# A change to a kernel

A Trainium2 kernel in Tile for eight cores. Each change is traced through the code before it is run; then its result is given, and at the end why.

## The inputs

From the reference program:

~~~python
kernel_name = 'mk_prb_d1_jaxref_r4_d312bd'
~~~

The reference program's inputs, by name, type and shape, before any split over the cores:

~~~text
L0_attn_x: bfloat16 [8, 1024, 256]
L0_attn_Wq: bfloat16 [256, 256]
L0_attn_Wk: bfloat16 [256, 256]
L0_attn_Wv: bfloat16 [256, 256]
L0_attn_Wo: bfloat16 [256, 256]
L0_ffn_col_emb: bfloat16 [16, 256]
L0_ffn_gate_w1: bfloat16 [256, 128]
L0_ffn_gate_b1: bfloat16 [128]
L0_ffn_gate_w2: bfloat16 [128, 16]
L0_ffn_gate_b2: bfloat16 [16]
L0_ffn_W_cols: bfloat16 [16, 256, 64]
L0_ffn_b_cols: bfloat16 [16, 64]
L0_ffn_proj_w: bfloat16 [1024, 256]
L0_ffn_proj_b: bfloat16 [256]
L0_ffn_ln_g: bfloat16 [256]
L0_ffn_ln_b: bfloat16 [256]
~~~

## The kernel

This version passes the check below.

~~~python
import numpy as np
import concourse.bass as bass
from concourse import mybir
from concourse.libnrt import (
    PhysicalAddress,
    get_dma_mask_from_physical,
    logical_to_physical_core_id,
)
BF = mybir.dt.bfloat16
F32 = mybir.dt.float32
F16 = mybir.dt.float16
AF = mybir.ActivationFunctionType
OP = mybir.AluOpType
AX = mybir.AxisListType
ET = mybir.EngineType
SHIFT = 40.0
SUM_LO = 1e-32
SUM_HI = 1e35
def input_shard_spec():
    return {"L0_attn_x": (("core_a", "core_b", "hbm"), None, None)}
def _rope_tables():
    inv = 1.0 / 10000.0 ** (np.arange(0, 16, 2, dtype=np.float64) / 16)
    ang = np.outer(np.arange(1024, dtype=np.float64), inv)
    full = np.concatenate([ang, ang], axis=1).T
    full = np.tile(full, (8, 1))
    return np.stack([np.cos(full), np.sin(full)], axis=1).astype(np.float16)
def _ident_rot():
    import ml_dtypes
    m = np.zeros((128, 256), np.float32)
    m[:, :128] = np.eye(128)
    for p in range(128):
        i = p % 16
        if i < 8:
            m[p + 8, 128 + p] = -1.0
        else:
            m[p - 8, 128 + p] = 1.0
    return m.astype(ml_dtypes.bfloat16)
def _masks():
    m = np.zeros((128, 10), np.float32)
    for p in range(128):
        m[p, (p // 16) % 2] = 1.0
        m[p, 2 + p // 16] = 1.0
    return m
def _steps():
    steps = []
    for g in range(2):
        for m in range(2):
            for kb in range(6):
                steps.append(("A", 2 * g + m, [(0, g, m, 1, kb, max(4, kb), 8 - max(4, kb))]))
            steps.append(("A", 2 * g + m, [(0, g, m, 1, 6, 6, 2), (256, g, m, 1, 7, 7, 1)]))
    for g in range(2):
        for m in range(2):
            steps.append(("B", 4 + g, [(0, g, m, 1, 0, 2, 2), (256, g, m, 1, 1, 2, 2)]))
            steps.append(("B", 4 + g, [(0, g, m, 1, 2, 2, 2), (256, g, m, 1, 3, 3, 1)]))
    steps.append(("D", 6, [(0, 0, 0, 2, 0, 0, 1), (256, 1, 0, 2, 0, 0, 1)]))
    for g in range(2):
        steps.append(("C", 7, [(0, g, 0, 2, 0, 1, 1), (256, g, 0, 2, 1, 1, 1)]))
    return steps
def kernel(tc, ins, outs):
    nc = tc.nc
    out = outs[0]
    I = {k[3:]: v for k, v in ins.items()}
    x = I["attn_x"]
    cs_d = nc.inline_tensor(_rope_tables())
    ir_d = nc.inline_tensor(_ident_rot())
    mk_d = nc.inline_tensor(_masks())
    with (
        tc.sbuf_pool(name="cst", bufs=1) as P1,
        tc.sbuf_pool(name="wk", bufs=3) as P2,
        tc.sbuf_pool(name="pp", bufs=8) as PP,
        tc.psum_pool(name="big", bufs=3) as PB,
        tc.psum_pool(name="av", bufs=1) as PA,
        tc.psum_pool(name="misc", bufs=1) as PM,
    ):
        def sb(shape, dt, name):
            return P1.tile(shape, dt, name=name)
        xs = sb([128, 8, 256], BF, "xs")
        xv = x[0].rearrange("(t p) d -> p t d", p=128)
        ir = sb([128, 256], BF, "ir")
        W = {n: sb([128, 2, 256], BF, n) for n in ("Wq", "Wk", "Wv", "Wo")}
        Wc = sb([128, 2, 16, 64], BF, "Wc")
        wcv = I["ffn_W_cols"][:, :, :].rearrange("c (k p) n -> k p c n", p=128)
        gw1 = sb([128, 2, 128], BF, "gw1")
        b1 = sb([128, 1], BF, "b1")
        bc8 = sb([8, 128], BF, "bc8")
        cs = sb([128, 2, 1024], F16, "cs")
        mk = sb([128, 10], F32, "mk")
        gw2 = sb([128, 16], BF, "gw2")
        ce = sb([16, 256], BF, "ce")
        gb2 = sb([128, 16], BF, "gb2")
        pw = sb([128, 8, 256], BF, "pw")
        bcs = {n: sb([128, 256], BF, n) for n in ("proj_b", "ln_g", "ln_b")}
        def kp(n):
            return I[n][:, :].rearrange("(k p) d -> p k d", p=128)
        nc.sync.dma_start(out=xs[:, 0:4, :], in_=xv[:, 0:4, :])
        nc.sync.dma_start(out=xs[:, 4:8, :], in_=xv[:, 4:8, :])
        nc.gpsimd.dma_start(out=ir[:], in_=ir_d[:, :])
        nc.sync.dma_start(out=W["Wk"][:], in_=kp("attn_Wk"))
        nc.gpsimd.dma_start(out=ce[:], in_=I["ffn_col_emb"][:, :])
        nc.gpsimd.dma_start(out=bc8[:], in_=I["ffn_b_cols"][:, :].rearrange("(j c) n -> j (c n)", c=2))
        nc.gpsimd.dma_start(out=b1[:], in_=I["ffn_gate_b1"][:].unsqueeze(1))
        nc.gpsimd.dma_start(out=mk[:], in_=mk_d[:, :])
        nc.sync.dma_start(out=W["Wq"][:], in_=kp("attn_Wq"))
        nc.sync.dma_start(out=gw1[:], in_=kp("ffn_gate_w1"))
        nc.sync.dma_start(out=Wc[:, 0], in_=wcv[0])
        nc.sync.dma_start(out=Wc[:, 1], in_=wcv[1])
        nc.sync.dma_start(out=cs[:], in_=cs_d[:, :, :])
        nc.sync.dma_start(out=W["Wv"][:], in_=kp("attn_Wv"))
        nc.sync.dma_start(out=W["Wo"][:], in_=kp("attn_Wo"))
        nc.sync.dma_start(out=gw2[:], in_=I["ffn_gate_w2"][:, :])
        nc.sync.dma_start(out=gb2[:], in_=I["ffn_gate_b2"][:].partition_broadcast(128))
        nc.sync.dma_start(out=pw[:], in_=I["ffn_proj_w"][:, :].rearrange("(j p) d -> p j d", p=128))
        for n in ("proj_b", "ln_g", "ln_b"):
            nc.sync.dma_start(out=bcs[n][:], in_=I["ffn_" + n][:].partition_broadcast(128))
        ident = ir[:, 0:128]
        eps = sb([128, 1], F32, "eps")
        nc.vector.memset(eps[:], 1e-5)
        wz = sb([128, 512], BF, "wz")
        nc.vector.memset(wz[:], 0.0)
        va = sb([128, 8, 16, 17], BF, "va")
        nc.gpsimd.memset(va[:, :, :, 16:17], 1.0)
        rank16 = sb([128, 16], F32, "rank16")
        nc.gpsimd.iota(rank16[:], pattern=[[-1, 16]], base=16, channel_multiplier=0, allow_small_or_imprecise_dtypes=True)
        st = sb([128, 8, 6], F32, "st")
        mv = sb([128, 8, 2], F32, "mv")
        rstd = sb([128, 8], F32, "rstd")
        xn = sb([128, 8, 256], BF, "xn")
        xnT = sb([128, 2, 1024], BF, "xnT")
        WT = {n: sb([128, 2, 2, 2, 128], BF, n + "T") for n in ("Wq", "Wk")}
        bcT = sb([128, 8], F32, "bcT")
        hT = sb([128, 1024], BF, "hT")
        ge = sb([128, 8, 1024], BF, "ge")
        kT = sb([128, 2, 1024], BF, "kT")
        qm = sb([128, 2, 2, 1024], BF, "qm")
        junk = sb([128, 256], F32, "junk")
        sums = sb([128, 2, 2], F32, "sums")
        msq = sb([128, 2], F32, "msq")
        nmr = sb([128, 8], F32, "nmr")
        def act_stats(t):
            i = t - 6
            nc.scalar.activation(junk[:], xs[:, t, :], AF.Square, accum_out=sums[:, 1, i:i + 1])
            nc.scalar.activation(junk[:], xs[:, t, :], AF.Identity, accum_out=sums[:, 0, i:i + 1])
        def norm(t):
            nc.vector.tensor_scalar(xn[:, t, :], xs[:, t, :], mv[:, t, 0:1], rstd[:, t:t + 1], OP.subtract, OP.mult)
        def norm_act(t):
            nc.scalar.activation(xn[:, t, :], xs[:, t, :], AF.Identity, bias=nmr[:, t:t + 1], scale=rstd[:, t:t + 1])
        def xn_tr(hf, pool, tag):
            tp = pool.tile([128, 2, 512], BF, name="tp", tag=tag)
            for t in range(4):
                for k in range(2):
                    nc.tensor.transpose(tp[:, k, t * 128:(t + 1) * 128], xn[:, 4 * hf + t, k * 128:(k + 1) * 128], ident)
            tps.append(tp)
        def xn_cp(hf):
            nc.vector.tensor_copy(out=xnT[:, :, 512 * hf:512 * hf + 512], in_=tps[hf][:])
        tps = []
        wps = {}
        def wt(n):
            ps = PB.tile([128, 2, 2, 256], F32, name="wps", tag="big")
            for ki in range(2):
                for do in range(2):
                    nc.tensor.matmul(ps[:, ki, do, :], W[n][:, do, ki * 128:(ki + 1) * 128], ir[:], start=(do == 0), stop=True, skip_group_check=True)
            wps[n] = ps
        def wt_cp(n, eng):
            dst = WT[n][:].rearrange("p a b c d -> p (a b c d)")
            src = wps[n][:].rearrange("p a b c -> p (a b c)")
            if eng is nc.scalar:
                nc.scalar.activation(dst, src, AF.Copy)
            else:
                nc.vector.tensor_copy(out=dst, in_=src)
        def half_mm(dst, w_of_k, c):
            for k in range(2):
                nc.tensor.matmul(dst, w_of_k(k), xnT[:, k, c * 512:(c + 1) * 512], start=(k == 0), stop=(k == 1))
        def rope(n, g, c0, w=512, pool=PB, tag="big"):
            pa = pool.tile([128, 2, w], F32, name="pa", tag=tag)
            cc = slice(c0, c0 + w)
            for r in range(2):
                for k in range(2):
                    first = k == 0 and (w == 512 or r == 0)
                    nc.tensor.matmul(pa[:, r, :], WT[n][:, k, g, r, :], xnT[:, k, cc], start=first, stop=True, skip_group_check=True)
            t1 = P2.tile([128, 2, w], BF, name="t1", tag="t1")
            nc.vector.tensor_tensor(t1[:], pa[:], cs[:, :, cc], OP.mult)
            if n == "Wk":
                nc.vector.tensor_tensor(kT[:, g, cc], t1[:, 0, :], t1[:, 1, :], OP.add)
            else:
                qr = P2.tile([128, w], BF, name="qr", tag="qr")
                nc.vector.tensor_tensor(qr[:], t1[:, 0, :], t1[:, 1, :], OP.add)
                for m in range(2):
                    nc.vector.tensor_scalar(qm[:, g, m, cc], qr[:], mk[:, m:m + 1], None, OP.mult)
        def rope_q(n, g, quarter):
            rope(n, g, 256 * quarter, 256, PM, "misc")
        def gelu_col(j):
            pc = PB.tile([128, 2, 512], F32, name="pc", tag="big")
            for c in range(2):
                half_mm(pc[:, c, :], lambda k: Wc[:, k, 2 * j:2 * j + 2, :].rearrange("p c n -> p (c n)"), c)
            nc.scalar.activation(ge[:, j, :], pc[:].rearrange("p a b -> p (a b)"), AF.Gelu, bias=bcT[:, j:j + 1])
        f = sb([128, 8, 256], F32, "f")
        xT = sb([128, 2, 1024], BF, "xT")
        chT = sb([128, 2, 2, 16], BF, "chT")
        L = sb([128, 8, 16], F32, "L")
        fs = sb([128, 8], F32, "fs")
        wts = sb([128, 8, 16], BF, "wts")
        wT = sb([16, 1024], BF, "wT")
        wbc = sb([128, 8, 1024], BF, "wbc")
        xpb = sb([128, 8, 256], BF, "xpb")
        xlb = sb([128, 8, 256], BF, "xlb")
        wd = nc.dram_tensor("w_bounce", [16, 1024], BF)
        VOT = sb([128, 2, 2, 256], BF, "VOT")
        sq = sb([16, 256], F32, "sq")
        ss = sb([16, 1], F32, "ss")
        rn = sb([16, 1], F32, "rn")
        c1 = sb([16, 256], F32, "c1")
        sm = sb([16, 1], F32, "sm")
        hi = sb([16, 2, 256], BF, "hi")
        fst = sb([128, 8], F32, "fst")
        def bg_v(t2, pool=PM, tag="misc"):
            pv = pool.tile([128, 2, 256], F32, name="pv", tag=tag)
            for t in range(2):
                tt = 2 * t2 + t
                for k in range(2):
                    nc.tensor.matmul(pv[:, t, :], xnT[:, k, tt * 128:(tt + 1) * 128], VOT[:, 0, k, :], start=(t == 0 and k == 0), stop=True, skip_group_check=True)
            nc.vector.tensor_copy(out=va[:, 2 * t2:2 * t2 + 2, :, 0:16], in_=pv[:].rearrange("p t (h d) -> p t h d", d=16))
        def bg_x(hf, pool=PM, tag="misc"):
            tp = pool.tile([128, 2, 512], BF, name="tp2", tag=tag)
            for t in range(4):
                for k in range(2):
                    nc.tensor.transpose(tp[:, k, t * 128:(t + 1) * 128], xs[:, 4 * hf + t, k * 128:(k + 1) * 128], ident)
            nc.vector.tensor_copy(out=xT[:, :, 512 * hf:512 * hf + 512], in_=tp[:])
        def bg_ce(pool, tag):
            tp = pool.tile([128, 2, 2, 16], BF, name="tpc", tag=tag)
            for k in range(2):
                for a in range(2):
                    nc.tensor.transpose(tp[:, k, a, :], hi[:, a, k * 128:(k + 1) * 128], ident[0:16, 0:16])
            nc.vector.tensor_copy(out=chT[:], in_=tp[:])
        def ce_prep():
            nc.vector.tensor_scalar(rn[:], rn[:], 1e-12, None, OP.max)
            nc.vector.reciprocal(out=rn[:], in_=rn[:])
            nc.vector.tensor_scalar(c1[:], ce[:], rn[:], None, OP.mult)
            nc.vector.tensor_reduce(out=sm[:], in_=c1[:], axis=AX.X, op=OP.add)
            nc.vector.tensor_scalar(sm[:], sm[:], 1.0 / 256, None, OP.mult)
            nc.vector.tensor_scalar(c1[:], c1[:], sm[:], None, OP.subtract)
            nc.vector.tensor_copy(out=hi[:, 0, :], in_=c1[:])
            nc.vector.tensor_tensor(hi[:, 1, :], c1[:], hi[:, 0, :], OP.subtract)
            nc.vector.tensor_tensor(fst[:], fst[:], rstd[:], OP.mult)
            nc.vector.tensor_scalar(fst[:], fst[:], 1e-12, None, OP.max)
            nc.vector.reciprocal(out=fst[:], in_=fst[:])
            nc.vector.tensor_tensor(fs[:], fst[:], rstd[:], OP.mult)
        pro = tc.manual_schedule(engines={ET.PE, ET.Activation, ET.DVE})
        pro.__enter__()
        nc.scalar.preload_act_table_set("sqrt_and_others")
        wp = PB.tile([128, 2, 512], F32, name="wp", tag="big")
        for i in range(8):
            nc.tensor.matmul(wp[:, i % 2, :], wz[:, 0:128], wz[:], start=True, stop=True)
        wt("Wk")
        wt("Wq")
        for t in range(6):
            nc.vector.bn_stats(out=st[:, t, :], in_=xs[:, t, :])
            if t:
                nc.vector.bn_aggr(out=mv[:, t - 1, :], in_=st[:, t - 1, :])
        nc.vector.bn_aggr(out=mv[:, 5, :], in_=st[:, 5, :])
        act_stats(6)
        act_stats(7)
        nc.vector.tensor_scalar(mv[:, 6:8, 0], sums[:, 0, :], 1.0 / 256, None, OP.mult)
        nc.vector.tensor_tensor(msq[:], mv[:, 6:8, 0], mv[:, 6:8, 0], OP.mult)
        nc.vector.scalar_tensor_tensor(mv[:, 6:8, 1], sums[:, 1, :], 1.0 / 256, msq[:], OP.mult, OP.subtract)
        nc.scalar.activation(rstd[:], mv[:, :, 1], AF.Sqrt, bias=eps[:])
        nc.vector.reciprocal(out=rstd[:], in_=rstd[:])
        nc.vector.scalar_tensor_tensor(nmr[:, 6:8], mv[:, 6:8, 0], -1.0, rstd[:, 6:8], OP.mult, OP.mult)
        for t in range(6):
            norm(t)
        for t in range(6, 8):
            nc.gpsimd.tensor_scalar(xn[:, t, :], xs[:, t, :], rstd[:, t:t + 1], nmr[:, t:t + 1], OP.mult, OP.add)
        nc.scalar.activation(fst[:], mv[:, :, 1], AF.Sqrt, scale=256.0)
        nc.scalar.activation(junk[0:16, :], ce[:], AF.Square, accum_out=ss[:])
        nc.scalar.activation(rn[:], ss[:], AF.Sqrt)
        nc.scalar.preload_act_table_set("gelu_and_others")
        for i in range(3):
            nc.tensor.matmul(wp[:, i % 2, :], wz[:, 0:128], wz[:], start=True, stop=True)
        xn_tr(0, PM, "misc")
        xn_cp(0)
        xn_tr(1, PA, "av")
        wt_cp("Wk", nc.scalar)
        xn_cp(1)
        wt_cp("Wq", nc.scalar)
        hps = PB.tile([128, 2, 512], F32, name="hps", tag="big")
        half_mm(hps[:, 0, :], lambda k: gw1[:, k, :], 0)
        half_mm(hps[:, 1, :], lambda k: gw1[:, k, :], 1)
        pt = PM.tile([128, 8], BF, name="pt", tag="misc")
        nc.tensor.transpose(pt[:], bc8[:], ident[0:8, 0:8])
        nc.vector.tensor_copy(out=bcT[:], in_=pt[:])
        nc.scalar.activation(hT[:], hps[:].rearrange("p a b -> p (a b)"), AF.Gelu, bias=b1[:])
        gelu_col(0)
        rope("Wk", 0, 0)
        gelu_col(1)
        rope("Wq", 0, 512)
        ce_prep()
        for j in range(2, 8):
            gelu_col(j)
            if j == 7:
                vo = PM.tile([128, 2, 2, 2, 128], BF, name="vo", tag="misc")
                for a, n in enumerate(("Wv", "Wo")):
                    for ki in range(2):
                        for do in range(2):
                            nc.tensor.transpose(vo[:, a, ki, do, :], W[n][:, do, ki * 128:(ki + 1) * 128], ident)
                nc.vector.tensor_copy(out=VOT[:].rearrange("p a b c -> p (a b c)"), in_=vo[:].rearrange("p a b c d -> p (a b c d)"))
        bg_ce(PA, "av")
        bg_v(0, PA, "av")
        bg_v(1)
        pre = nc.scalar.preload_act_table_set("natural_log_exp_and_others")
        pro.__exit__(None, None, None)
        aft = tc.issue_after(pre.ins)
        aft.__enter__()
        gl = sb([128, 8, 16], F32, "gl")
        mx = sb([128, 8], F32, "mx")
        ex = sb([128, 8, 16], F32, "ex")
        eq = sb([128, 8, 16], F32, "eq")
        mr = sb([128, 8], F32, "mr")
        se = sb([128, 8], F32, "se")
        b3 = lambda a: a.unsqueeze(1).to_broadcast([128, 8, 16])
        b8 = lambda a: a.unsqueeze(2).to_broadcast([128, 8, 16])
        pgs = []
        def gate_a(part):
            if part == 0:
                pgs.append(PM.tile([128, 8, 32], F32, name="pg", tag="misc"))
            pg = pgs[0]
            first = part == 0
            for t in range(4 * part, 4 * part + 4):
                tt = slice(t * 128, (t + 1) * 128)
                nc.tensor.matmul(pg[:, t, 16:32], hT[:, tt], gw2[:], start=first, stop=True, skip_group_check=True)
                first = False
                for k in range(2):
                    for a in range(2):
                        nc.tensor.matmul(pg[:, t, 0:16], xT[:, k, tt], chT[:, k, a, :], start=False, stop=True, skip_group_check=True)
            if part == 0:
                return
            nc.vector.tensor_tensor(gl[:], pg[:, :, 16:32], b3(gb2[:]), OP.add)
            nc.vector.tensor_tensor(L[:], pg[:, :, 0:16], b8(fs[:]), OP.mult)
            nc.vector.tensor_scalar(gl[:], gl[:], -43.0, None, OP.max)
        def gate_a2():
            nc.scalar.activation(gl[:], gl[:], AF.Exp, scale=-1.0)
            nc.scalar.activation(gl[:], gl[:], AF.Ln, bias=1.0)
            nc.scalar.activation(gl[:], gl[:], AF.Exp, scale=-1.0)
        def gate_b():
            nc.vector.tensor_tensor(L[:], L[:], gl[:], OP.add)
            nc.vector.tensor_reduce(out=mx[:], in_=L[:], axis=AX.X, op=OP.max)
            nc.vector.tensor_tensor(L[:], L[:], b8(mx[:]), OP.subtract)
            nc.vector.scalar_tensor_tensor(eq[:], L[:], 0.0, b3(rank16[:]), OP.is_ge, OP.mult)
            nc.vector.tensor_reduce(out=mr[:], in_=eq[:], axis=AX.X, op=OP.max)
            nc.vector.tensor_tensor(eq[:], eq[:], b8(mr[:]), OP.is_ge)
        def gate_b2():
            nc.scalar.activation(ex[:], L[:], AF.Exp)
        def gate_c():
            nc.vector.tensor_reduce(out=se[:], in_=ex[:], axis=AX.X, op=OP.add)
            nc.vector.reciprocal(out=se[:], in_=se[:])
            nc.vector.tensor_tensor(wts[:], eq[:], b8(se[:]), OP.mult)
        def bg_w():
            tp = PM.tile([16, 1024], BF, name="tpw", tag="misc")
            for t in range(8):
                nc.tensor.transpose(tp[:, t * 128:(t + 1) * 128], wts[:, t, :], ident)
            nc.vector.tensor_copy(out=wT[:], in_=tp[:])
            nc.sync.dma_start(out=wd[:, :], in_=wT[:])
            for h in (1, 0):
                ts = slice(512 * h, 512 * h + 512)
                for c2 in range(2):
                    nc.sync.dma_start(
                        out=wbc[64 * c2:64 * c2 + 64, :, ts],
                        in_=wd[:, ts].rearrange("(j c) t -> c j t", c=2)[c2].partition_broadcast(64),
                    )
        def bg_comb(h, q):
            ts = slice(512 * h, 512 * h + 512)
            js = slice(2 * q, 2 * q + 2)
            nc.vector.tensor_tensor(ge[:, js, ts], ge[:, js, ts], wbc[:, js, ts], OP.mult)
        def bg_pre(t):
            nc.gpsimd.tensor_tensor(xpb[:, t, :], xn[:, t, :], bcs["proj_b"][:], OP.add)
            nc.gpsimd.tensor_tensor(xlb[:, t, :], xs[:, t, :], bcs["ln_b"][:], OP.add)
        pys = {}
        def bg_y(t, half):
            if half == 0:
                pys[t] = [PM.tile([128, 256], F32, name="py", tag="misc")]
            py = pys[t][0]
            for j in range(4 * half, 4 * half + 4):
                nc.tensor.matmul(py[:], ge[:, j, t * 128:(t + 1) * 128], pw[:, j, :], start=(j == 0), stop=(j == 7))
            if half == 0:
                return
            y = P2.tile([128, 256], F32, name="y", tag="y")
            nc.vector.tensor_tensor(y[:], py[:], xpb[:, t, :], OP.add)
            s6 = P2.tile([128, 6], F32, name="s6", tag="s6")
            m2 = P2.tile([128, 2], F32, name="m2", tag="m2")
            r2 = P2.tile([128, 1], F32, name="r2", tag="r2")
            nc.vector.bn_stats(out=s6[:], in_=y[:])
            nc.vector.bn_aggr(out=m2[:], in_=s6[:])
            pys[t] = (y, m2, r2)
        def bg_r(t):
            y, m2, r2 = pys[t]
            nc.scalar.activation(r2[:], m2[:, 1:2], AF.Ln, bias=eps[:])
            nc.scalar.activation(r2[:], r2[:], AF.Exp, scale=-0.5)
        def bg_z(t):
            y, m2, r2 = pys[t]
            z = P2.tile([128, 256], BF, name="z", tag="z")
            nc.vector.tensor_scalar(z[:], y[:], m2[:, 0:1], r2[:], OP.subtract, OP.mult)
            nc.vector.tensor_tensor(z[:], z[:], bcs["ln_g"][:], OP.mult)
            nc.vector.tensor_tensor(f[:, t, :], z[:], xlb[:, t, :], OP.add)
        o = sb([128, 8, 256], BF, "o")
        rsum = sb([128, 8, 16], F32, "rsum")
        sm2 = sb([128, 2], F32, "sm2")
        okb = sb([128, 1], BF, "okb")
        one = sb([128, 16], BF, "one")
        nc.vector.memset(one[:], 1.0)
        flag = sb([16, 16], F32, "flag")
        flags = sb([16, 8, 16], F32, "flags")
        bad = sb([1, 1], mybir.dt.int32, "bad")
        steps = _steps()
        BASE = {"A": (4, 4), "B": (2, 2), "C": (1, 1), "D": (0, 1)}
        avt = {}
        Ps = {}
        def do_scores(b):
            _, _, items = steps[b]
            for half in range(2):
                sc = PB.tile([128, 2, 512], F32, name="sc", tag="big")
                P = PP.tile([128, 2, 512], BF, name="P", tag="P")
                Ps[b, half] = (sc, P)
                for n, (off, g, m0, nm, kb, qb0, nqb) in enumerate(items):
                    for c in range(2):
                        i = 2 * half + c
                        pr = slice(32 * i, 32 * i + 32)
                        nc.tensor.matmul(
                            sc[:, c, off:off + 128 * nqb * nm],
                            kT[pr, g, kb * 128:(kb + 1) * 128],
                            qm[pr, g, m0:m0 + nm, qb0 * 128:(qb0 + nqb) * 128],
                            start=(n == 0), stop=True, skip_group_check=True,
                            tile_position=(32 * i, 0),
                        )
            w = max(off + 128 * nqb * nm for (off, g, m0, nm, kb, qb0, nqb) in items)
            for half in range(2):
                sc, P = Ps[b, half]
                nc.scalar.activation(P[:, :, 0:w], sc[:, :, 0:w], AF.Exp, bias=-SHIFT, scale=0.25)
                diag = [it for it in items if it[4] == it[5]]
                if len(diag) == 2 and diag[1][0] == 256 and diag[0][3] == 2:
                    diag = [(0, 0, 0, 4, 0, 0, 1)]
                for (off, g, m0, nm, kb, qb0, nqb) in diag:
                    blk = P[:, :, off:off + 128 * nm].rearrange("p b (h q) -> p b h q", h=nm)
                    nc.gpsimd.affine_select(blk, blk, pattern=[[0, 2], [0, nm], [1, 128]], compare_op=OP.is_ge, fill=0.0, base=0, channel_multiplier=-1)
        def do_av(b, half):
            name, grp, items = steps[b]
            base, nq = BASE[name]
            H = {"A": 4, "B": 8, "C": 16, "D": 16}[name]
            first = half == 0 and (b == 0 or steps[b - 1][1] != grp)
            last = half == 1 and (b == len(steps) - 1 or steps[b + 1][1] != grp)
            if first:
                pool, tag = (PM, "misc") if name == "D" else (PA, "av")
                avt[grp] = pool.tile([128, nq, H, 17], F32, name="avp", tag=tag)
            av = avt[grp]
            P = Ps[b, half][1]
            for (off, g, m0, nm, kb, qb0, nqb) in items:
                for c in range(2):
                    i = 2 * half + c
                    for mm in range(nm):
                        h = 8 * g + 2 * i + m0 + mm
                        for q in range(nqb):
                            c0 = off + 128 * (mm * nqb + q)
                            nc.tensor.matmul(
                                av[:, qb0 + q - base, i if H == 4 else h % H, :],
                                P[:, c, c0:c0 + 128],
                                va[:, kb, h, :],
                                start=first, stop=True, skip_group_check=True,
                            )
                            first = False
            if last:
                g = items[0][1]
                hs = {"A": slice(8 * g + items[0][2], 8 * g + 8, 2), "B": slice(8 * g, 8 * g + 8), "C": slice(0, 16), "D": slice(0, 16)}[name]
                rec = P2.tile([128, nq, H], F32, name="rec", tag="rec")
                rs = rsum[:, base:base + nq, hs]
                nc.vector.tensor_scalar(rs, av[:, :, :, 16], 1e-36, None, OP.max)
                nc.vector.reciprocal(out=rec[:], in_=rs)
                dst = o[:, base:base + nq, :].rearrange("p t (h d) -> p t h d", d=16)[:, :, hs, :]
                nc.vector.tensor_tensor(dst, av[:, :, :, 0:16], rec[:].unsqueeze(3).to_broadcast([128, nq, H, 16]), OP.mult)
        PIECES = {"A0": (4, 5), "A1": (6, 7), "B": (2, 3), "C": (1,), "D": (0,)}
        ovw = out[:, :, :].rearrange("r (t p) d -> p t r d", p=128)
        land = {n: sb([128, 8, len(ts), 256], BF, "land" + n) for n, ts in PIECES.items()}
        resp = {n: sb([128, len(ts), 256], BF, "res" + n) for n, ts in PIECES.items()}
        oTt = {}
        def fin1(n, pool=PM, tag="misc"):
            ts = PIECES[n]
            tp = pool.tile([128, len(ts), 2, 128], BF, name="tpo", tag=tag)
            for i, t in enumerate(ts):
                for k in range(2):
                    nc.tensor.transpose(tp[:, i, k, :], o[:, t, k * 128:(k + 1) * 128], ident)
            oTt[n] = P2.tile([128, len(ts), 2, 128], BF, name="oT", tag="oT")
            nc.vector.tensor_copy(out=oTt[n][:], in_=tp[:])
        def fin2(n, pool=PM, tag="misc"):
            ts = PIECES[n]
            po = pool.tile([128, len(ts), 256], F32, name="po", tag=tag)
            for i in range(len(ts)):
                for k in range(2):
                    nc.tensor.matmul(po[:, i, :], oTt[n][:, i, k, :], VOT[:, 1, k, :], start=(i == 0 and k == 0), stop=True, skip_group_check=True)
            nc.vector.tensor_tensor(resp[n][:], po[:], f[:, ts[0]:ts[-1] + 1, :], OP.add)
        def send(n):
            ts = PIECES[n]
            sem = cc.sems[list(PIECES).index(n)]
            for arm in tc.SwitchCoreId([ET.Pool, ET.SP]):
                rank = arm.logical % 8
                base = arm.logical - rank
                def phys(r):
                    return logical_to_physical_core_id(base + r, arm.node_id_4, trn_type="TRN2")
                def mask(r):
                    return get_dma_mask_from_physical(phys(r), phys(0))
                if rank != 0:
                    pa = PhysicalAddress.from_phys(phys(0), node_id=arm.node_id_4)
                    cc.remote_dma(
                        land[n][:, rank], resp[n][:],
                        remote_sem=sem, pid=pa.pnc, routing_id=pa.rid, dma_engine_mask=mask(rank),
                    )
                else:
                    nc.sync.dma_start(out=ovw[:, ts[0]:ts[-1] + 1, 0, :], in_=resp[n][:])
                    cc.wait_entry_barrier(synchronizes=[land[n][:]])
                    cnt = sum(bin(mask(r)).count("1") for r in range(1, 8))
                    cc.wait_inc(sem, cnt, acquire=[land[n][:]])
                    for i, t in enumerate(ts):
                        nc.sync.dma_start(out=ovw[:, t, 1:8, :], in_=land[n][:, 1:8, i, :])
        def check_sums():
            rf = rsum[:].rearrange("p a b -> p (a b)")
            nc.vector.tensor_reduce(out=sm2[:, 0:1], in_=rf, axis=AX.X, op=OP.min)
            nc.vector.tensor_reduce(out=sm2[:, 1:2], in_=rf, axis=AX.X, op=OP.max)
            nc.vector.tensor_scalar(sm2[:, 0:1], sm2[:, 0:1], SUM_LO, None, OP.is_ge)
            nc.vector.scalar_tensor_tensor(okb[:], sm2[:, 1:2], SUM_HI, sm2[:, 0:1], OP.is_le, OP.mult)
            pf = PB.tile([16, 16], F32, name="pf", tag="big")
            nc.tensor.matmul(pf[:], one[:], okb[:].to_broadcast([128, 16]), start=True, stop=True)
            nc.vector.tensor_copy(out=flag[:], in_=pf[:])
        def share_flag():
            sem = cc.sems[len(PIECES)]
            inc = cc.remote_dma_broadcast_einops(flags[:], flag[:], remote_sem=sem, repeat="R p f -> S p R f")
            cc.wait_inc(sem, inc, acquire=[flags[:]])
        def exact():
            neg = ge[:, 0, :]
            pb = ge[:, 1, :]
            pt2 = ge[:, 2, :].rearrange("p (k q) -> p k q", k=8)
            res = ge[:, 4:6, :].rearrange("p a (t d) -> p (a t) d", d=256)
            with tc.sbuf_pool(name="exact", bufs=1) as PE1:
                key = PE1.tile([128, 1024], F32, name="key")
                nc.gpsimd.iota(key[:], pattern=[[1, 1024]], base=0, channel_multiplier=-1, allow_small_or_imprecise_dtypes=True)
                thr = PE1.tile([128, 1], F32, name="thr")
                nc.vector.memset(thr[:], 0.0)
                with tc.For_i(0, 8, 1) as t:
                    nc.vector.tensor_scalar(neg, key[:], thr[:], -1e30, OP.is_gt, OP.mult)
                    nc.vector.tensor_scalar(thr[:], thr[:], 128.0, None, OP.add)
                    qx = PE1.tile([128, 2, 128], BF, name="qx")
                    nc.vector.tensor_tensor(qx[:], qm[:, :, 0, bass.ds(t * 128, 128)], qm[:, :, 1, bass.ds(t * 128, 128)], OP.add)
                    ot = PE1.tile([128, 256], BF, name="ot")
                    with tc.For_i(0, 2, 1) as g:
                        kg = PE1.tile([128, 1024], BF, name="kg")
                        nc.vector.tensor_copy(out=kg[:], in_=kT[:, bass.ds(g, 1), :].rearrange("p g k -> p (g k)"))
                        with tc.For_i(0, 8, 1) as j:
                            qe = PE1.tile([128, 128], BF, name="qe")
                            nc.vector.tensor_scalar(qe[:], qx[:, bass.ds(g, 1), :].rearrange("p g q -> p (g q)"), mk[:, bass.ds(j + 2, 1)], None, OP.mult)
                            ve = PE1.tile([128, 8, 17], BF, name="ve")
                            nc.vector.tensor_copy(out=ve[:], in_=va[:, :, bass.ds(g * 8 + j, 1), :].rearrange("p k h d -> p k (h d)"))
                            sc = PB.tile([128, 1024], F32, name="xsc", tag="big")
                            for c in range(2):
                                nc.tensor.matmul(sc[:, 512 * c:512 * c + 512], qe[:], kg[:, 512 * c:512 * c + 512], start=True, stop=True)
                            sm = PE1.tile([128, 1024], F32, name="sm")
                            nc.vector.tensor_tensor(sm[:], sc[:], neg, OP.add)
                            m = PE1.tile([128, 1], F32, name="m")
                            nc.vector.tensor_reduce(out=m[:], in_=sm[:], axis=AX.X, op=OP.max)
                            nc.vector.tensor_scalar(m[:], m[:], -0.25, None, OP.mult)
                            nc.scalar.activation(pb, sm[:], AF.Exp, bias=m[:], scale=0.25)
                            tp = PM.tile([128, 8, 128], BF, name="xtp", tag="misc")
                            for kb in range(8):
                                nc.tensor.transpose(tp[:, kb, :], pb[:, 128 * kb:128 * kb + 128], ident)
                            nc.vector.tensor_copy(out=pt2, in_=tp[:])
                            av = PA.tile([128, 17], F32, name="xav", tag="av")
                            for kb in range(8):
                                nc.tensor.matmul(av[:], pt2[:, kb, :], ve[:, kb, :], start=(kb == 0), stop=(kb == 7))
                            nc.vector.reciprocal(out=m[:], in_=av[:, 16:17])
                            nc.vector.tensor_scalar(ot[:, bass.ds(g * 128 + j * 16, 16)], av[:, 0:16], m[:], None, OP.mult)
                    tp2 = PM.tile([128, 2, 128], BF, name="xto", tag="misc")
                    for k in range(2):
                        nc.tensor.transpose(tp2[:, k, :], ot[:, k * 128:(k + 1) * 128], ident)
                    oT2 = PE1.tile([128, 2, 128], BF, name="oT2")
                    nc.vector.tensor_copy(out=oT2[:], in_=tp2[:])
                    po = PA.tile([128, 256], F32, name="xpo", tag="av")
                    for k in range(2):
                        nc.tensor.matmul(po[:], oT2[:, k, :], VOT[:, 1, k, :], start=(k == 0), stop=(k == 1))
                    nc.vector.tensor_tensor(res[:, bass.ds(t, 1), :].rearrange("p t d -> p (t d)"), po[:], f[:, bass.ds(t, 1), :].rearrange("p t d -> p (t d)"), OP.add)
            with tc.collective(replica_groups=[list(range(8))], shared_outs=[land[n][:] for n in PIECES], sems=len(PIECES)) as c2:
                for n, sem in zip(PIECES, c2.sems):
                    ts = PIECES[n]
                    inc = c2.remote_dma_broadcast_einops(
                        land[n][:].rearrange("p r t d -> p r (t d)"), res[:, ts[0]:ts[-1] + 1, :].rearrange("p t d -> p (t d)"),
                        remote_sem=sem, repeat="R p f -> S p R f",
                    )
                    c2.wait_inc(sem, inc, acquire=[land[n][:]])
                    for i, t in enumerate(ts):
                        nc.sync.dma_start(out=ovw[:, t], in_=land[n][:, :, i, :])
        slots = {}
        def at(b, fn, *args):
            slots.setdefault(b, []).append((fn, args))
        at(0, bg_x, 0, PA, "av")
        at(0, rope_q, "Wk", 0, 2)
        at(1, rope_q, "Wk", 0, 3)
        at(2, bg_v, 2)
        at(3, bg_v, 3)
        at(4, bg_x, 1)
        at(5, gate_a, 0)
        at(6, gate_a, 1)
        at(7, gate_a2)
        at(8, rope_q, "Wk", 1, 0)
        at(8, gate_b)
        at(9, rope_q, "Wk", 1, 1)
        at(9, gate_b2)
        at(10, rope_q, "Wq", 1, 2)
        at(10, gate_c)
        at(12, bg_w)
        at(11, rope_q, "Wq", 1, 3)
        at(13, rope_q, "Wk", 1, 2)
        at(15, rope_q, "Wk", 1, 3)
        for t in range(8):
            at(6 + t, bg_pre, t)
        for i in range(4):
            at(16 + i // 2, bg_comb, 1, i)
            at(20 + i, bg_comb, 0, i)
        for t, a, b in ((4, 17, 18), (5, 19, 19), (6, 21, 22), (7, 23, 23), (2, 25, 25), (3, 26, 26), (1, 27, 27), (0, 28, 29)):
            at(a, bg_y, t, 0)
            at(b, bg_y, t, 1)
            at(b + 1, bg_r, t)
            at(b + 2, bg_z, t)
        at(20, rope_q, "Wq", 0, 1)
        at(24, rope_q, "Wq", 1, 1)
        at(14, rope_q, "Wq", 0, 0)
        at(7, rope_q, "Wq", 1, 0)
        at(30, fin1, "A0")
        at(31, fin2, "A0")
        at(31, send, "A0")
        at(32, fin1, "A1")
        at(33, fin2, "A1")
        at(33, send, "A1")
        at(38, fin2, "B", PB, "big")
        at(38, send, "B")
        at(39, fin1, "D", PB, "big")
        at(40, fin2, "D", PB, "big")
        at(40, send, "D")
        at(41, fin1, "C", PB, "big")
        at(41, fin2, "C", PB, "big")
        at(41, check_sums)
        at(41, send, "C")
        at(41, share_flag)
        N = len(steps)
        pre_av = {38: [(fin1, ("B", PB, "big"))]}
        with tc.collective(replica_groups=[list(range(8))], shared_outs=[land[n][:] for n in PIECES] + [flags[:]], sems=len(PIECES) + 1) as cc, tc.manual_schedule(engines={ET.PE, ET.Activation, ET.DVE}):
            late = []
            for b in range(max(slots) + 1):
                if b < N:
                    do_scores(b)
                for fn, args in pre_av.get(b, ()):
                    fn(*args)
                ends = False
                if 0 <= b - 2 < N:
                    for h in late:
                        do_av(b - 2, h)
                    do_av(b - 2, 1)
                    ends = 1 < b < N and steps[b - 2][1] != steps[b - 1][1]
                late = [0] if ends else []
                for fn, args in slots.get(b, ()):
                    fn(*args)
                if 0 <= b - 1 < N and not ends:
                    do_av(b - 1, 0)
        aft.__exit__(None, None, None)
        allf = sb([1, 1], F32, "allf")
        nc.vector.tensor_reduce(out=allf[:], in_=flags[0:1, :, 0:1], axis=AX.XY, op=OP.min)
        nc.vector.tensor_scalar(bad[:], allf[:], 127.5, None, OP.is_lt)
        rv = nc.values_load(bad[0:1, 0:1], min_val=0, max_val=1)
        with tc.If(rv > 0):
            exact()
~~~

## The check

Each version is built for the chip and then run in the instruction-level simulator with its race detector on. The run must end, and the outputs must be finite and agree with the reference within bounds. A version can fail by a data race, a semaphore race, a deadlock, NaN or inf, wrong values, a read of memory that it has not written, or a refusal by the build. The simulator fills memory that was never written with NaN and refuses most reads of bytes that still belong to an earlier tile. Tile gives a tile its slot at its first write; tiles of one tag take their slots in the order in which the code first writes them, while other ready work may be reordered; a deadlock over slots is found when the kernel is built. The race detector takes semaphore waits and drains, with what follows from them, as order. Queue order serves between TensorE's matmuls and transposes, except in the row-tile case below; on another engine it does not order a compute instruction's write after an earlier compute instruction's read, whatever the distance. It also counts as data races, when nothing orders them, two engines on one PSUM bank and 32-partition quadrant, reads included; two matmuls from different row tiles of one tiling mode into one bank and quadrant; and two Pool instructions in which different Q7 cores both read or both write the same 16 partitions, the cores being counted from each operand's start partition. A wait on an engine's compute instruction covers its earlier compute instructions. Most reads of SBUF or PSUM bytes last written under another tensor's name are refused, padding included.

## Change 1, to the kernel above

~~~diff
--- before.py
+++ after.py
@@ -54,7 +54,7 @@
             steps.append(("B", 4 + g, [(0, g, m, 1, 2, 2, 2), (256, g, m, 1, 3, 3, 1)]))
     steps.append(("D", 6, [(0, 0, 0, 2, 0, 0, 1), (256, 1, 0, 2, 0, 0, 1)]))
     for g in range(2):
-        steps.append(("C", 7, [(0, g, 0, 2, 0, 1, 1), (256, g, 0, 2, 1, 1, 1)]))
+        steps.append(("C", 7 + g, [(0, g, 0, 2, 0, 1, 1), (256, g, 0, 2, 1, 1, 1)]))
     return steps
 def kernel(tc, ins, outs):
     nc = tc.nc
@@ -442,11 +442,11 @@
         def do_av(b, half):
             name, grp, items = steps[b]
             base, nq = BASE[name]
-            H = {"A": 4, "B": 8, "C": 16, "D": 16}[name]
+            H = {"A": 4, "B": 8, "C": 8, "D": 16}[name]
             first = half == 0 and (b == 0 or steps[b - 1][1] != grp)
             last = half == 1 and (b == len(steps) - 1 or steps[b + 1][1] != grp)
             if first:
-                pool, tag = (PM, "misc") if name == "D" else (PA, "av")
+                pool, tag = (PM, "misc") if name == "D" else (PB, "big") if grp == 8 else (PA, "av")
                 avt[grp] = pool.tile([128, nq, H, 17], F32, name="avp", tag=tag)
             av = avt[grp]
             P = Ps[b, half][1]
@@ -466,7 +466,7 @@
                             first = False
             if last:
                 g = items[0][1]
-                hs = {"A": slice(8 * g + items[0][2], 8 * g + 8, 2), "B": slice(8 * g, 8 * g + 8), "C": slice(0, 16), "D": slice(0, 16)}[name]
+                hs = {"A": slice(8 * g + items[0][2], 8 * g + 8, 2), "B": slice(8 * g, 8 * g + 8), "C": slice(8 * g, 8 * g + 8), "D": slice(0, 16)}[name]
                 rec = P2.tile([128, nq, H], F32, name="rec", tag="rec")
                 rs = rsum[:, base:base + nq, hs]
                 nc.vector.tensor_scalar(rs, av[:, :, :, 16], 1e-36, None, OP.max)
@@ -478,14 +478,19 @@
         land = {n: sb([128, 8, len(ts), 256], BF, "land" + n) for n, ts in PIECES.items()}
         resp = {n: sb([128, len(ts), 256], BF, "res" + n) for n, ts in PIECES.items()}
         oTt = {}
-        def fin1(n, pool=PM, tag="misc"):
+        def fin1(n, pool=PM, tag="misc", ks=(0, 1)):
             ts = PIECES[n]
-            tp = pool.tile([128, len(ts), 2, 128], BF, name="tpo", tag=tag)
+            if n not in oTt:
+                oTt[n] = P2.tile([128, len(ts), 2, 128], BF, name="oT", tag="oT")
+            tp = pool.tile([128, len(ts), len(ks), 128], BF, name="tpo", tag=tag)
             for i, t in enumerate(ts):
-                for k in range(2):
-                    nc.tensor.transpose(tp[:, i, k, :], o[:, t, k * 128:(k + 1) * 128], ident)
-            oTt[n] = P2.tile([128, len(ts), 2, 128], BF, name="oT", tag="oT")
-            nc.vector.tensor_copy(out=oTt[n][:], in_=tp[:])
+                for k in ks:
+                    nc.tensor.transpose(tp[:, i, k - ks[0], :], o[:, t, k * 128:(k + 1) * 128], ident)
+            nc.vector.tensor_copy(out=oTt[n][:, :, ks[0]:ks[-1] + 1, :], in_=tp[:])
+        def warm(n):
+            wp = PM.tile([128, 512], F32, name="wp2", tag="misc")
+            for _ in range(n):
+                nc.tensor.matmul(wp[:], wz[:, 0:128], wz[:], start=True, stop=True)
         def fin2(n, pool=PM, tag="misc"):
             ts = PIECES[n]
             po = pool.tile([128, len(ts), 256], F32, name="po", tag=tag)
@@ -614,54 +619,63 @@
         at(15, rope_q, "Wk", 1, 3)
         for t in range(8):
             at(6 + t, bg_pre, t)
+        at(5, warm, 1)
+        at(6, warm, 1)
+        at(16, rope_q, "Wq", 0, 1)
+        at(17, rope_q, "Wq", 1, 1)
         for i in range(4):
-            at(16 + i // 2, bg_comb, 1, i)
+            at(17 + i // 2, bg_comb, 1, i)
             at(20 + i, bg_comb, 0, i)
-        for t, a, b in ((4, 17, 18), (5, 19, 19), (6, 21, 22), (7, 23, 23), (2, 25, 25), (3, 26, 26), (1, 27, 27), (0, 28, 29)):
+        for t, a, b in ((4, 18, 19), (5, 20, 20), (6, 21, 22), (7, 23, 23), (2, 24, 24), (3, 25, 25), (1, 26, 26), (0, 27, 28)):
             at(a, bg_y, t, 0)
             at(b, bg_y, t, 1)
             at(b + 1, bg_r, t)
             at(b + 2, bg_z, t)
-        at(20, rope_q, "Wq", 0, 1)
-        at(24, rope_q, "Wq", 1, 1)
-        at(14, rope_q, "Wq", 0, 0)
-        at(7, rope_q, "Wq", 1, 0)
+        at(29, warm, 2)
         at(30, fin1, "A0")
+        at(30, warm, 1)
         at(31, fin2, "A0")
         at(31, send, "A0")
         at(32, fin1, "A1")
+        at(32, warm, 1)
         at(33, fin2, "A1")
         at(33, send, "A1")
-        at(38, fin2, "B", PB, "big")
-        at(38, send, "B")
-        at(39, fin1, "D", PB, "big")
-        at(40, fin2, "D", PB, "big")
-        at(40, send, "D")
-        at(41, fin1, "C", PB, "big")
-        at(41, fin2, "C", PB, "big")
-        at(41, check_sums)
-        at(41, send, "C")
-        at(41, share_flag)
+        for b in range(34, 38):
+            at(b, warm, 2)
         N = len(steps)
-        pre_av = {38: [(fin1, ("B", PB, "big"))]}
         with tc.collective(replica_groups=[list(range(8))], shared_outs=[land[n][:] for n in PIECES] + [flags[:]], sems=len(PIECES) + 1) as cc, tc.manual_schedule(engines={ET.PE, ET.Activation, ET.DVE}):
             late = []
-            for b in range(max(slots) + 1):
-                if b < N:
-                    do_scores(b)
-                for fn, args in pre_av.get(b, ()):
-                    fn(*args)
+            for b in range(N - 1):
+                do_scores(b)
                 ends = False
-                if 0 <= b - 2 < N:
+                if b >= 2:
                     for h in late:
                         do_av(b - 2, h)
                     do_av(b - 2, 1)
-                    ends = 1 < b < N and steps[b - 2][1] != steps[b - 1][1]
-                late = [0] if ends else []
+                    ends = steps[b - 2][1] != steps[b - 1][1]
+                late = [0] if ends and b < N - 2 else []
                 for fn, args in slots.get(b, ()):
                     fn(*args)
-                if 0 <= b - 1 < N and not ends:
+                if b >= 1 and not late:
                     do_av(b - 1, 0)
+            do_scores(N - 1)
+            fin1("B", PB, "big")
+            do_av(N - 3, 1)
+            fin2("B", PB, "big")
+            send("B")
+            do_av(N - 2, 0)
+            fin1("D", PB, "big")
+            do_av(N - 2, 1)
+            fin2("D", PB, "big")
+            send("D")
+            do_av(N - 1, 0)
+            fin1("C", PM, "misc", (0,))
+            do_av(N - 1, 1)
+            fin1("C", PA, "av", (1,))
+            fin2("C", PB, "big")
+            check_sums()
+            send("C")
+            share_flag()
         aft.__exit__(None, None, None)
         allf = sb([1, 1], F32, "allf")
         nc.vector.tensor_reduce(out=allf[:], in_=flags[0:1, :, 0:1], axis=AX.XY, op=OP.min)
~~~

### Trace

1. The hunks in order.
- `_steps`: the two C steps get groups 7 and 8 in place of a shared 7.
- `do_av`: H for C goes from 16 to 8; group 8 takes its accumulator from PB tag "big", group 7 stays in PA "av"; `hs` for C becomes `slice(8*g, 8*g+8)`.
- `fin1`: gains `ks`; `oTt[n]` is made once, `tp` holds `len(ks)` blocks, and the copy writes only those blocks.
- `warm(n)`: new; a [128, 512] F32 tile "wp2" in PM tag "misc", written by n matmuls and read by nobody.
- Slot table: `warm` enters slots 5, 6, 29, 30, 32 and 34 to 37; `rope_q` "Wq" 0 1 and 1 1 move to slots 16 and 17; "Wq" 0 0 (slot 14) and "Wq" 1 0 (slot 7) are deleted; `bg_comb(1, ·)` and `bg_y` shift.
- Main loop: runs to b = N-2, followed by a straight-line tail with `fin1`, `fin2`, `send`, `check_sums` and `share_flag`.

2. Step count: A gives 2·2·7 = 28 (0 to 27), B gives 8 (28 to 35), D is 36, C is 37 and 38. N = 39, so the loop runs b = 0 to 37. At b = 36, `ends` compares steps 34 and 35, both group 5, so it is false and `do_av(35, 0)` runs. At b = 37 steps 35 and 36 differ, but `b < N - 2` is false, so `late = []`. `do_av(35, 1)` closes group 5 and then `do_av(36, 0)` runs. The tail issues 36 half 1, 37 halves 0 and 1, and 38 halves 0 and 1. Every half is issued once.

3. C groups. Step 37 has g = 0, heads 0 to 7, index `h % 8`; step 38 has g = 1, heads 8 to 15, index 0 to 7. `avp` is [128, 1, 8, 17], 544 bytes, inside one bank. `first` is true for both, because 36/37 and 37/38 differ in group; each clears its own bank. `rsum[:, 1:2, hs]` and the `o` slices cover heads 0 to 7, then 8 to 15. Nothing is left out.

4. `fin1("C", PM, "misc", (0,))` reads `o[:, 1, 0:128]`, heads 0 to 7, after `do_av(37, 1)` wrote them. The call with `(1,)` reads columns 128 to 255 after `do_av(38, 1)`. The index `k - ks[0]` is 0 in both, and the copies fill `oTt["C"][:, :, 0:1]` and `[:, :, 1:2]` before `fin2`. "oT" has three slots; B, D and C fit. This hunk closes.

5. PSUM slots: PB is three tiles of 4 KiB (6 banks), PA one bank, PM one bank. The "wp2" tile is 512·4 = 2048 bytes, exactly one bank, so it fits. "misc" has `bufs=1`, so each "misc" tile must be finished with before the next is first written. The question is whether any "misc" tile is held across a `warm`.

6. Tiles held across calls in "misc" are `pg` and `py`, plus D's `avp`. For `py`: t=4 opens in slot 18 and closes in 19; t=6 in 21 and 22; t=0 in 27 and 28. After the change slot 19 starts with `bg_y(4, 1)`; slot 22 has `bg_comb`, `bg_y(6, 1)` and a `bg_r`, and none of the others takes "misc"; slot 28 holds `bg_y(0, 1)`. `warm` first returns in slot 29. The moved `rope_q` calls lie in 16 and 17, before the first `py`. No `py` is straddled.

7. D's `avp` is first written in `do_av(36, 0)` at b = 37, after `warm(2)` from slot 37, since slots run before that `do_av`. Until `do_av(36, 1)` the tail uses PB for `fin1("B", PB, "big")` and `fin2("B", PB, "big")`. The next "misc" tile is the C half, after D's last block has read `avp`. This closes too.

8. `pg` is the remaining one. `at(5, gate_a, 0)` is registered well before the new `at(5, warm, 1)`, and `slots.setdefault(b, []).append` keeps that order. Slot 5 therefore runs `gate_a(0)` and then `warm(1)`. Slot 6 starts with `gate_a(1)`.

9. `gate_a(0)` does `pgs.append(PM.tile([128, 8, 32], F32, name="pg", tag="misc"))`, writes t = 0 to 3 into `pg`, then `if part == 0: return`. Nothing has read it. `warm(1)` then makes "wp2" in the same tag and issues `nc.tensor.matmul(wp[:], ...)`, its first write, which needs the only slot.

10. `pg` is not finished with: `gate_a(1)` takes `pg = pgs[0]`, writes t = 4 to 7, and only then do the DVE reads `gl` and `L` come. A release depends on all accessors of the tile, so `pg` cannot be released before those.

11. Could the scheduler place `gate_a(1)` ahead of the warm matmul? The loop is under `tc.manual_schedule(engines={ET.PE, ET.Activation, ET.DVE})`, which includes TensorE, so PE instructions keep the code's order: `gate_a(0)`, warm matmul, the rest of slot 5's `do_av(4, 0)`, slot 6's scores, `do_av(4, 1)`, `gate_a(1)`. The warm matmul waits for the release of `pg`; the release waits for `gate_a(1)` matmuls behind it on the same queue. That is a cycle. A second bank cannot be found, since 6 + 1 + 1 = 8 banks are all taken and the tag has one slot. The old code had no "misc" tile between the two gate parts: slot 5 held `gate_a(0)` alone, and slot 6 began with `gate_a(1)`.

12. The other early `warm`, in slot 6, comes after `gate_a(1)` and `bg_pre(0)`. It waits only on the DVE reads of `pg` already issued, and it would resolve.

13. Deleted rope calls. Writers of `qm` for g = 0: the prologue `rope("Wq", 0, 512)` writes columns 512 to 1023, and `rope_q("Wq", 0, 1)` writes 256 to 511. For g = 1: quarters 2 and 3 in slots 10 and 11, quarter 1 in slot 17. Nothing writes columns 0 to 255 for either g. Step D reads `qm[pr, g, 0:2, 0:128]`, and C reads `128:256`.

14. These are never-written bytes of a "cst" tile, and the matmuls of step 36 would read them, a read of memory that the kernel has not written. This is a second certain fault, but it needs the simulator to run as far as step 36.

15. The moved Wq quarter 1 (columns 256 to 511) is first needed by the B steps from 28 on; slots 16 and 17 are in time. `wbc` for h = 1 is loaded from slot 12 and first used by `bg_comb` in slot 17, a data dependency that Tile tracks. `warm`'s bf16 operands `wz` were zeroed at the start, and 512 columns fill one bank, the limit per matmul stated by the Trainium skill's PSUM page. No legality fault appears.

16. Ranking: the slot cycle around `pg` and "wp2" in "misc" (steps 8 to 11) is found when the kernel is built, on every schedule that keeps TensorE's order. The missing quarter 0 of `qm` would come only in a run. The forecast is a deadlock at build, with the unwritten queries as the failure behind it.

Verdict before the run: it deadlocks (chance of passing: 2 in 100).

### Result

The version deadlocked.

~~~text
concourse.bass_interp.DeadlockException: Deadlock detected!
Tile wp2_624 (needed by I-625, InstMatmult from kernel.py::493) is waiting for a slot of tag 'misc' of pool 'misc' (bufs=1); all of that tag's slots are held by pg_603.
If the tiles on a line above must be live at the same time, raise bufs= for their tag or give some of them another tag.
Core 0, ins I-626, InstMatmult from kernel.py::460 deadlocked waiting for instruction I-625, InstMatmult from kernel.py::493 to start in instruction I-626
Core 0, ins I-627, InstMatmult from kernel.py::460 deadlocked waiting for instruction I-626, InstMatmult from kernel.py::460 to start in instruction I-627
Core 0, ins I-628, InstMatmult from kernel.py::460 deadlocked waiting for instruction I-627, InstMatmult from kernel.py::460 to start in instruction I-628
Core 0, ins I-630, InstMatmult from kernel.py::460 deadlocked waiting for instruction I-629, InstMatmult from kernels/tile_own_5
~~~

## Trying a fix

Steps 9 to 11: `pg_603` holds the only "misc" slot, so `wp2_624`, first written by I-625 (line 493), waits; I-626 onward (line 460) queue behind it. The message is cut after I-630. Warming must precede `gate_a(0)`. Steps 13 and 14: both quarter-0 Wq calls must return.

~~~diff
--- before.py
+++ after.py
@@ -605,4 +605,5 @@
         at(3, bg_v, 3)
         at(4, bg_x, 1)
+        at(5, warm, 1)
         at(5, gate_a, 0)
         at(6, gate_a, 1)
@@ -620,6 +621,7 @@
         for t in range(8):
             at(6 + t, bg_pre, t)
-        at(5, warm, 1)
         at(6, warm, 1)
+        at(7, rope_q, "Wq", 1, 0)
+        at(14, rope_q, "Wq", 0, 0)
         at(16, rope_q, "Wq", 0, 1)
         at(17, rope_q, "Wq", 1, 1)
~~~

Slot 5 now writes "wp2" before `pg`, and slot 6 starts with `gate_a(1)`, so no "misc" tile comes between the gate parts. The restored ropes in slots 7 and 14 meet no open `pg` or `py` and fill columns 0 to 255 of `qm` before D and C. No pool grows: PSUM stays at 8 banks. The remaining risk is the new tail, which has not yet run, though its slots and half counts close on paper. Chance of passing: 86 in 100.

The patched version passed the check.

The pass confirms that both Wq calls and the moved warm-up build and run together. No hunk was tested alone, and the patched version was not run on a chip. The patch cures the slot fault for the check and keeps every `warm`; it gives up only the warm-up's place between the gate parts. Slot 4, after `bg_x(1)`, would also do by the code. The sentence "Warming must precede `gate_a(0)`" is too strict: a `warm` after `gate_a(1)` is also free of the cycle, as the one in slot 6 shows.

## Why change 1 failed

The deciding rule is one live tile per tag at `bufs=1`, released only after its last accessor. The pool line gives the one slot, and the message names `pg_603` as its holder. The manual order keeps the `gate_a(1)` matmuls, which still write `pg`, behind the waiting warm matmul on TensorE. Before the change, no other `misc` tile was first written between the two gate parts. The second fault's rule is that each column of `qm` must be written before it is read. The calls for `qm` quarter 0 in slots 7 and 14 kept to it.

On a chip. The build stops while the instructions are being ordered, so no program exists and nothing reaches a chip.

The trace in hindsight. Steps 8 to 11 decided the case, and the result bears out steps 9 to 11.

Steps 6 and 7 hold slips that change nothing in the forecast. Step 6 puts a `bg_r` in slot 22; the entries there are `bg_comb(0, 2)`, `bg_z(5)` and `bg_y(6, 1)`, and `bg_z` takes no `misc` tile either. Its list of `misc` tiles held across calls also misses the `tp` of `xn_tr(0, PM, "misc")`, which `xn_cp(0)` reads on the next line of the prologue, with no `warm` between. Step 7 places `fin2("B", PB, "big")` before `do_av(36, 1)`; the tail issues it after, and it uses PB in any case.

The result does not settle steps 13 and 14. The code shows that no line of the failing version writes columns 0 to 255 of `qm`, but the read of them in step 36 was never run; the patched version restores both calls. The patched version keeps the slot-6 `warm` after `gate_a(1)` and passes, which bears out step 12.

To carry over. When a change adds a tile to a tag under a manual engine order, list every tile of that tag that is opened in one call and finished in a later one, and check, with the registration order within each slot, that they do not hold all of its `bufs` when the new tile is first written. When calls are moved, check also that each deleted one reappears if what it wrote is still read.
